# Order of the per-batch x1 loads and output stores in the sync engine's loop of mix_block

A Trainium2 kernel in raw Bass, reviewed for correctness before it was run.

## The reference

~~~python
import numpy as np
import jax
import jax.numpy as jnp
def _softmax(x, axis=-1):
    return jax.nn.softmax(x, axis=axis)
def _gelu(x):
    return jax.nn.gelu(x, approximate=True)
def _silu(x):
    return jax.nn.silu(x)
def _sigmoid(x):
    return jax.nn.sigmoid(x)
def _layernorm(x, axis=-1, eps=1e-05):
    m = jnp.mean(x, axis=axis, keepdims=True)
    v = jnp.var(x, axis=axis, keepdims=True)
    return (x - m) / jnp.sqrt(v + eps)
def _scatter_add(tgt, idx, src, axis=0):
    return tgt.at[idx].add(src)
def _segment_sum(src, seg, n):
    return jax.ops.segment_sum(src, seg, n)
kernel_name = 'mk_prb_d2_jaxref_r4_dcc29a'
def setup_inputs(seed: int=0):
    np.random.seed(seed)
    _w = jnp.asarray
    def _L0_attn_setup():
        import jax, jax.numpy as jnp
        import numpy as np
        NUM_HEADS = 16
        def _rope_tables(seq_len, head_dim, dtype):
            pos = jnp.arange(seq_len, dtype=jnp.float32)
            inv = jnp.power(10000.0, -2.0 * jnp.arange(head_dim // 2, dtype=jnp.float32) / head_dim)
            ang = pos[:, None] * inv[None, :]
            cos = jnp.repeat(jnp.cos(ang), 2, axis=-1).astype(dtype)
            sin = jnp.repeat(jnp.sin(ang), 2, axis=-1).astype(dtype)
            return (cos[None, None], sin[None, None])
        def _rotate_half_interleaved(x):
            x2 = jnp.stack([-x[..., 1::2], x[..., ::2]], axis=-1)
            return x2.reshape(x.shape)
        key = jax.random.key(seed)
        k0, k1, k2, k3 = jax.random.split(key, 4)
        B, N, C = (2, 512, 256)
        s = 1.0 / np.sqrt(C)
        return {'x': jax.random.normal(k0, (B, N, C), dtype=jnp.float32), 'Wq': jax.random.normal(k1, (C, C), dtype=jnp.float32) * s, 'Wk': jax.random.normal(k2, (C, C), dtype=jnp.float32) * s, 'Wv': jax.random.normal(k3, (C, C), dtype=jnp.float32) * s}
    _L0_attn_in = _L0_attn_setup()
    def _L0_ffn_setup():
        import jax, jax.numpy as jnp
        import numpy as np
        CAPACITY_FACTOR = 1.25
        key = jax.random.key(seed)
        k1, k2, k3, k4 = jax.random.split(key, 4)
        B, S, D, E, H = (2, 512, 256, 16, 1024)
        inputs = jax.random.normal(k1, (B, S, D), dtype=jnp.float32)
        gate_w = jax.random.normal(k2, (E, D), dtype=jnp.float32) / np.float32(np.sqrt(D))
        w1 = jax.random.normal(k3, (E, D, H), dtype=jnp.float32) / np.float32(np.sqrt(D))
        w2 = jax.random.normal(k4, (E, H, D), dtype=jnp.float32) / np.float32(np.sqrt(H))
        return {'inputs': inputs, 'gate_w': gate_w, 'w1': w1, 'w2': w2}
    _L0_ffn_in = _L0_ffn_setup()
    def _L1_attn_setup():
        import jax, jax.numpy as jnp
        import numpy as np
        D_MODEL = 256
        D_STATE = 16
        D_CONV = 4
        EXPAND = 2
        D_INNER = EXPAND * D_MODEL
        DT_RANK = D_MODEL // 16
        BATCH, SEQLEN = (2, 256)
        def _mamba_fwd(hidden_states, in_proj_w, conv1d_w, conv1d_b, x_proj_w, dt_proj_w, dt_proj_b, A_log, D_param, out_proj_w):
            Bsz, L, _ = hidden_states.shape
            xz = jnp.einsum('bld,ed->ble', hidden_states, in_proj_w)
            x, z = jnp.split(xz, 2, axis=-1)
            xc = jnp.transpose(x, (0, 2, 1))
            kern = conv1d_w[:, None, :]
            conv = jax.lax.conv_general_dilated(xc, kern, window_strides=(1,), padding=[(D_CONV - 1, 0)], dimension_numbers=('NCH', 'OIH', 'NCH'), feature_group_count=D_INNER)
            u = jax.nn.silu(conv + conv1d_b[None, :, None])
            ut = jnp.transpose(u, (0, 2, 1))
            x_dbl = jnp.einsum('bld,rd->blr', ut, x_proj_w)
            dt_low = x_dbl[..., :DT_RANK]
            B_var = x_dbl[..., DT_RANK:DT_RANK + D_STATE]
            C_var = x_dbl[..., DT_RANK + D_STATE:]
            delta = jax.nn.softplus(jnp.einsum('blr,dr->bld', dt_low, dt_proj_w) + dt_proj_b)
            A = -jnp.exp(A_log)
            dA = jnp.exp(delta[..., None] * A)
            dBu = delta[..., None] * B_var[:, :, None, :] * ut[..., None]
            def step(h, inp):
                da, dbu, c = inp
                h = da * h + dbu
                y = jnp.einsum('bdn,bn->bd', h, c)
                return (h, y)
            h0 = jnp.zeros((Bsz, D_INNER, D_STATE), dtype=hidden_states.dtype)
            _, ys = jax.lax.scan(step, h0, (jnp.moveaxis(dA, 1, 0), jnp.moveaxis(dBu, 1, 0), jnp.moveaxis(C_var, 1, 0)))
            y = jnp.moveaxis(ys, 0, 1)
            y = y + ut * D_param
            out_z = y * jax.nn.silu(z)
            return jnp.einsum('bld,ed->ble', out_z, out_proj_w)
        key = jax.random.key(seed)
        ks = jax.random.split(key, 9)
        f32 = jnp.float32
        hidden_states = jax.random.normal(ks[0], (BATCH, SEQLEN, D_MODEL), dtype=f32)
        in_proj_w = jax.random.normal(ks[1], (2 * D_INNER, D_MODEL), dtype=f32) * D_MODEL ** (-0.5)
        conv1d_w = jax.random.normal(ks[2], (D_INNER, D_CONV), dtype=f32) * D_CONV ** (-0.5)
        conv1d_b = jax.random.normal(ks[3], (D_INNER,), dtype=f32) * 0.1
        x_proj_w = jax.random.normal(ks[4], (DT_RANK + 2 * D_STATE, D_INNER), dtype=f32) * D_INNER ** (-0.5)
        dt_std = DT_RANK ** (-0.5)
        dt_proj_w = jax.random.uniform(ks[5], (D_INNER, DT_RANK), dtype=f32, minval=-dt_std, maxval=dt_std)
        dt_proj_b = jax.random.normal(ks[6], (D_INNER,), dtype=f32) * 0.1
        A_log = jnp.log(jnp.tile(jnp.arange(1, D_STATE + 1, dtype=f32), (D_INNER, 1)))
        D_param = jnp.ones((D_INNER,), dtype=f32)
        out_proj_w = jax.random.normal(ks[7], (D_MODEL, D_INNER), dtype=f32) * D_INNER ** (-0.5)
        return dict(hidden_states=hidden_states, in_proj_w=in_proj_w, conv1d_w=conv1d_w, conv1d_b=conv1d_b, x_proj_w=x_proj_w, dt_proj_w=dt_proj_w, dt_proj_b=dt_proj_b, A_log=A_log, D_param=D_param, out_proj_w=out_proj_w)
    _L1_attn_in = _L1_attn_setup()
    def _L1_ffn_setup():
        import jax, jax.numpy as jnp
        import numpy as np
        BLOCK_SIZE = 32
        FP6_E2M3_MAX = 7.5
        def _build_fp6_e2m3_grid():
            vals = set()
            for bits in range(64):
                s = bits >> 5 & 1
                e = bits >> 3 & 3
                m = bits & 7
                v = m / 8.0 if e == 0 else (1.0 + m / 8.0) * 2.0 ** (e - 1)
                vals.add(-v if s else v)
            return np.array(sorted(vals), dtype=np.float32)
        _GRID = jnp.asarray(_build_fp6_e2m3_grid())
        def _nearest_on_grid(x, grid):
            idx = jnp.clip(jnp.searchsorted(grid, x), 0, grid.shape[0] - 1)
            idx_lo = jnp.maximum(idx - 1, 0)
            v_hi = grid[idx]
            v_lo = grid[idx_lo]
            return jnp.where(jnp.abs(x - v_lo) <= jnp.abs(x - v_hi), v_lo, v_hi)
        def _mx_quantize(t, eps=1e-30):
            rows, K = t.shape
            blocks = t.reshape(rows, K // BLOCK_SIZE, BLOCK_SIZE)
            scales = jnp.maximum(jnp.max(jnp.abs(blocks), axis=-1) / FP6_E2M3_MAX, eps)
            q = _nearest_on_grid(blocks / scales[..., None], _GRID)
            return (q, scales)
        key = jax.random.key(seed)
        k1, k2, k3 = jax.random.split(key, 3)
        x = jax.random.normal(k1, (8, 2048, 256), dtype=jnp.float32)
        weight = jax.random.normal(k2, (256, 256), dtype=jnp.float32) * 0.02
        bias = jax.random.normal(k3, (256,), dtype=jnp.float32) * 0.02
        return {'x': x, 'weight': weight, 'bias': bias}
    _L1_ffn_in = _L1_ffn_setup()
    _d = {'L0_attn_x': _L0_attn_in['x'], 'L0_attn_Wq': _L0_attn_in['Wq'], 'L0_attn_Wk': _L0_attn_in['Wk'], 'L0_attn_Wv': _L0_attn_in['Wv'], 'L0_ffn_gate_w': _L0_ffn_in['gate_w'], 'L0_ffn_w1': _L0_ffn_in['w1'], 'L0_ffn_w2': _L0_ffn_in['w2'], 'L1_attn_in_proj_w': _L1_attn_in['in_proj_w'], 'L1_attn_conv1d_w': _L1_attn_in['conv1d_w'], 'L1_attn_conv1d_b': _L1_attn_in['conv1d_b'], 'L1_attn_x_proj_w': _L1_attn_in['x_proj_w'], 'L1_attn_dt_proj_w': _L1_attn_in['dt_proj_w'], 'L1_attn_dt_proj_b': _L1_attn_in['dt_proj_b'], 'L1_attn_A_log': _L1_attn_in['A_log'], 'L1_attn_D_param': _L1_attn_in['D_param'], 'L1_attn_out_proj_w': _L1_attn_in['out_proj_w'], 'L1_ffn_weight': _L1_ffn_in['weight'], 'L1_ffn_bias': _L1_ffn_in['bias']}
    _x0 = _d['L0_attn_x']
    _d['L0_attn_x'] = jax.random.normal(jax.random.fold_in(jax.random.key(seed), 1), (8, 512, 256), dtype=_x0.dtype)
    del _x0
    return _d
def reference(L0_attn_x, L0_attn_Wq, L0_attn_Wk, L0_attn_Wv, L0_ffn_gate_w, L0_ffn_w1, L0_ffn_w2, L1_attn_in_proj_w, L1_attn_conv1d_w, L1_attn_conv1d_b, L1_attn_x_proj_w, L1_attn_dt_proj_w, L1_attn_dt_proj_b, L1_attn_A_log, L1_attn_D_param, L1_attn_out_proj_w, L1_ffn_weight, L1_ffn_bias):
    def _L0_attn_ref(x, Wq, Wk, Wv):
        import jax, jax.numpy as jnp
        import numpy as np
        NUM_HEADS = 16
        def _rope_tables(seq_len, head_dim, dtype):
            pos = jnp.arange(seq_len, dtype=jnp.float32)
            inv = jnp.power(10000.0, -2.0 * jnp.arange(head_dim // 2, dtype=jnp.float32) / head_dim)
            ang = pos[:, None] * inv[None, :]
            cos = jnp.repeat(jnp.cos(ang), 2, axis=-1).astype(dtype)
            sin = jnp.repeat(jnp.sin(ang), 2, axis=-1).astype(dtype)
            return (cos[None, None], sin[None, None])
        def _rotate_half_interleaved(x):
            x2 = jnp.stack([-x[..., 1::2], x[..., ::2]], axis=-1)
            return x2.reshape(x.shape)
        B, N, C = x.shape
        H = NUM_HEADS
        D = C // H
        scale = D ** (-0.5)
        def heads(y):
            return y.reshape(B, N, H, D).transpose(0, 2, 1, 3)
        q = heads(x @ Wq.T)
        k = heads(x @ Wk.T)
        v = heads(x @ Wv.T)
        cos, sin = _rope_tables(N, D, x.dtype)
        q = q * cos + _rotate_half_interleaved(q) * sin
        k = k * cos + _rotate_half_interleaved(k) * sin
        attn = jnp.einsum('bhnd,bhmd->bhnm', q, k) * scale
        attn = jax.nn.softmax(attn, axis=-1)
        out = jnp.einsum('bhnm,bhmd->bhnd', attn, v)
        return out.transpose(0, 2, 1, 3).reshape(B, N, C)
    def _L0_ffn_ref(inputs, gate_w, w1, w2):
        import jax, jax.numpy as jnp
        import numpy as np
        CAPACITY_FACTOR = 1.25
        orig_shape = inputs.shape
        D = orig_shape[-1]
        tokens = inputs.reshape(-1, D)
        T = tokens.shape[0]
        E = gate_w.shape[0]
        C = int(CAPACITY_FACTOR * T / E)
        logits = tokens @ gate_w.T
        probs = jax.nn.softmax(logits, axis=-1)
        expert_idx = jnp.argmax(probs, axis=-1)
        mask = jax.nn.one_hot(expert_idx, E, dtype=jnp.int32)
        locations = jnp.cumsum(mask, axis=0) - 1
        mask = mask * (locations < C)
        loc_oh = jax.nn.one_hot(locations, C, dtype=probs.dtype)
        sec_mask = mask[:, :, None].astype(probs.dtype) * loc_oh
        combine_weights = probs[:, :, None] * sec_mask
        dispatch = jnp.einsum('tec,td->ecd', sec_mask, tokens)
        h = jax.nn.relu(jnp.einsum('ecd,edh->ech', dispatch, w1))
        expert_out = jnp.einsum('ech,ehd->ecd', h, w2)
        ans = jnp.einsum('tec,ecd->td', combine_weights, expert_out)
        return ans.reshape(orig_shape)
    def _L1_attn_ref(hidden_states, in_proj_w, conv1d_w, conv1d_b, x_proj_w, dt_proj_w, dt_proj_b, A_log, D_param, out_proj_w):
        import jax, jax.numpy as jnp
        import numpy as np
        D_MODEL = 256
        D_STATE = 16
        D_CONV = 4
        EXPAND = 2
        D_INNER = EXPAND * D_MODEL
        DT_RANK = D_MODEL // 16
        BATCH, SEQLEN = (2, 256)
        def _mamba_fwd(hidden_states, in_proj_w, conv1d_w, conv1d_b, x_proj_w, dt_proj_w, dt_proj_b, A_log, D_param, out_proj_w):
            Bsz, L, _ = hidden_states.shape
            xz = jnp.einsum('bld,ed->ble', hidden_states, in_proj_w)
            x, z = jnp.split(xz, 2, axis=-1)
            xc = jnp.transpose(x, (0, 2, 1))
            kern = conv1d_w[:, None, :]
            conv = jax.lax.conv_general_dilated(xc, kern, window_strides=(1,), padding=[(D_CONV - 1, 0)], dimension_numbers=('NCH', 'OIH', 'NCH'), feature_group_count=D_INNER)
            u = jax.nn.silu(conv + conv1d_b[None, :, None])
            ut = jnp.transpose(u, (0, 2, 1))
            x_dbl = jnp.einsum('bld,rd->blr', ut, x_proj_w)
            dt_low = x_dbl[..., :DT_RANK]
            B_var = x_dbl[..., DT_RANK:DT_RANK + D_STATE]
            C_var = x_dbl[..., DT_RANK + D_STATE:]
            delta = jax.nn.softplus(jnp.einsum('blr,dr->bld', dt_low, dt_proj_w) + dt_proj_b)
            A = -jnp.exp(A_log)
            dA = jnp.exp(delta[..., None] * A)
            dBu = delta[..., None] * B_var[:, :, None, :] * ut[..., None]
            def step(h, inp):
                da, dbu, c = inp
                h = da * h + dbu
                y = jnp.einsum('bdn,bn->bd', h, c)
                return (h, y)
            h0 = jnp.zeros((Bsz, D_INNER, D_STATE), dtype=hidden_states.dtype)
            _, ys = jax.lax.scan(step, h0, (jnp.moveaxis(dA, 1, 0), jnp.moveaxis(dBu, 1, 0), jnp.moveaxis(C_var, 1, 0)))
            y = jnp.moveaxis(ys, 0, 1)
            y = y + ut * D_param
            out_z = y * jax.nn.silu(z)
            return jnp.einsum('bld,ed->ble', out_z, out_proj_w)
        return _mamba_fwd(hidden_states, in_proj_w, conv1d_w, conv1d_b, x_proj_w, dt_proj_w, dt_proj_b, A_log, D_param, out_proj_w)
    def _L1_ffn_ref(x, weight, bias):
        import jax, jax.numpy as jnp
        import numpy as np
        BLOCK_SIZE = 32
        FP6_E2M3_MAX = 7.5
        def _build_fp6_e2m3_grid():
            vals = set()
            for bits in range(64):
                s = bits >> 5 & 1
                e = bits >> 3 & 3
                m = bits & 7
                v = m / 8.0 if e == 0 else (1.0 + m / 8.0) * 2.0 ** (e - 1)
                vals.add(-v if s else v)
            return np.array(sorted(vals), dtype=np.float32)
        _GRID = jnp.asarray(_build_fp6_e2m3_grid())
        def _nearest_on_grid(x, grid):
            idx = jnp.clip(jnp.searchsorted(grid, x), 0, grid.shape[0] - 1)
            idx_lo = jnp.maximum(idx - 1, 0)
            v_hi = grid[idx]
            v_lo = grid[idx_lo]
            return jnp.where(jnp.abs(x - v_lo) <= jnp.abs(x - v_hi), v_lo, v_hi)
        def _mx_quantize(t, eps=1e-30):
            rows, K = t.shape
            blocks = t.reshape(rows, K // BLOCK_SIZE, BLOCK_SIZE)
            scales = jnp.maximum(jnp.max(jnp.abs(blocks), axis=-1) / FP6_E2M3_MAX, eps)
            q = _nearest_on_grid(blocks / scales[..., None], _GRID)
            return (q, scales)
        batch_shape = x.shape[:-1]
        in_features = x.shape[-1]
        x2 = x.astype(jnp.float32).reshape(-1, in_features)
        w2 = weight.astype(jnp.float32)
        xq, xs = _mx_quantize(x2)
        wq, ws = _mx_quantize(w2)
        xd = (xq * xs[..., None]).reshape(x2.shape)
        wd = (wq * ws[..., None]).reshape(w2.shape)
        out = xd @ wd.T + bias
        return out.reshape(*batch_shape, -1)
    x = L0_attn_x
    xn = _layernorm(x, axis=-1)
    x = x + _L0_attn_ref(xn, L0_attn_Wq, L0_attn_Wk, L0_attn_Wv) + _L0_ffn_ref(xn, L0_ffn_gate_w, L0_ffn_w1, L0_ffn_w2)
    xn = _layernorm(x, axis=-1)
    x = x + _L1_attn_ref(xn, L1_attn_in_proj_w, L1_attn_conv1d_w, L1_attn_conv1d_b, L1_attn_x_proj_w, L1_attn_dt_proj_w, L1_attn_dt_proj_b, L1_attn_A_log, L1_attn_D_param, L1_attn_out_proj_w) + _L1_ffn_ref(xn, L1_ffn_weight, L1_ffn_bias)
    return x
_drawn_inputs = setup_inputs
def setup_inputs(seed=0):
    import zlib
    import numpy as np
    out = dict(_drawn_inputs(seed))
    spreads = {'L1_attn_D_param': (1.0, 0.2)}
    factors = {'L1_ffn_bias': 3.714}
    for name, (base, spread) in spreads.items():
        noise = np.random.default_rng([zlib.crc32(name.encode()), seed]).standard_normal(out[name].shape)
        drawn = base * np.exp(spread * noise) if base else spread * noise
        out[name] = jnp.asarray(drawn.astype(out[name].dtype))
    for name, factor in factors.items():
        out[name] = (out[name] * factor).astype(out[name].dtype)
    return out
~~~

## The kernel before

This version passed the check below.

Parts that the change does not touch are left out, as marked.

~~~python
from contextlib import ExitStack
import concourse.bass as bass
from concourse import mybir
F32 = mybir.dt.float32
BF16 = mybir.dt.bfloat16
I32 = mybir.dt.int32
U32 = mybir.dt.uint32
ALU = mybir.AluOpType
ACT = mybir.ActivationFunctionType
AX = mybir.AxisListType
P = 128
BATCH, SEQ, DM = 8, 512, 256
TT = SEQ // P
NT = BATCH * TT
KD = DM // P
HEADS, HD = 16, 16
GH = 4
GROUPS = HEADS // GH
VW = 32
EXPERTS, HID = 16, 1024
HC = HID // P
CAP = int(1.25 * BATCH * SEQ / EXPERTS)
SLOTS = EXPERTS * CAP
SLOT_TILES = [(0, P), (P, P), (2 * P, CAP - 2 * P)]
DI = 512
DC = DI // P
NS = 16
DTR = 16
TAPS = 4
NG = 4
EPS = 1e-5
SCALE = HD ** -0.5
QB = 32
NBLK = DM // QB
GRID_MAX = 7.5
K_PARTS = [0, 1, 2, 0, 1, 0]
Q_PARTS = [0, 0, 0, 1, 1, 2]
STACK = HD * len(K_PARTS)
MROWS = 3
def route_block(nc, io, sb):
    with ExitStack() as ctx:
        def buf(name, shape, dt=F32):
            return ctx.enter_context(nc.sbuf_tensor(name, shape, dt))
        def sem(name):
            return ctx.enter_context(nc.semaphore(name))
# ... lines 46 to 68 left out
        xt_ps = ctx.enter_context(nc.psum_tensor("xt_ps1", [P, KD, SEQ], F32))
        lg_ps = ctx.enter_context(nc.psum_tensor("lg_ps", [P, TT, EXPERTS], F32))
        cum_ps = ctx.enter_context(nc.psum_tensor("cum_ps", [P, NT, EXPERTS], F32))
        tot_ps = ctx.enter_context(nc.psum_tensor("tot_ps", [P, NT, EXPERTS], F32))
# ... lines 73 to 228 left out
def attend_block(nc, io, sb):
    with ExitStack() as ctx:
        def buf(name, shape, dt=F32):
            return ctx.enter_context(nc.sbuf_tensor(name, shape, dt))
        def sem(name):
            return ctx.enter_context(nc.semaphore(name))
# ... lines 235 to 261 left out
        ps = ctx.enter_context(nc.psum_tensor("ps2", [P, 8, SEQ], F32))
# ... lines 263 to 298 left out
        ST = [0, 2]
        S0 = 4
        PV = 6
        TURN = 7
        QK = [(0, 1), (2, 3), (6, 7), (4, 5)]
        V0 = 0
        ROWS = [2, 0]
        HIDE = [6, 2]
        E_OUT = [(4, 5), (6, 3)]
        STEPS = 2 * TT
        ALL = GROUPS * STEPS
        LOOK = 14
        PB = 4
        TILES = len(SLOT_TILES)
# ... lines 313 to 574 left out
                    pe.wait_ge(rope_done, b * 4 + 3)
                    for h in range(HC):
                        hide(0, h)
                    pe.wait_ge(rope_done, b * 4 + 4)
                    for j in range(TILES):
                        expert_out(0, j)
                    pe.wait_ge(stacked, (b + 1) * 16 * 2 * len(K_PARTS))
                    pe.wait_ge(v_copied, b * 2 + 2)
                    pe.wait_ge(e_copied, (2 * b + 1) * TILES)
                    for n in range(LOOK):
                        scores(n, 0)
                        scores(n, 1)
                        if n == 0:
                            turn_rows(1)
                        elif n <= HC:
                            hide(1, n - 1)
                        elif n <= HC + TILES:
                            expert_out(1, n - HC - 1)
                        if n == STEPS + 1:
                            turn_maxima(0)
                    pe.wait_ge(e_copied, (2 * b + 2) * TILES)
                    for n in range(ALL):
                        scores_t(n)
                        if n + LOOK < ALL:
                            scores(n + LOOK, 0)
                        if n:
                            weigh(n - 1)
                        g, s = n // STEPS, n % STEPS
                        if g and s == 1:
                            turn_values(g - 1)
                        if n + LOOK < ALL:
                            scores(n + LOOK, 1)
                        ahead = n + LOOK - 1
                        if ahead % STEPS == 0 and ahead // STEPS in range(2, GROUPS + 1):
                            turn_maxima(ahead // STEPS - 1)
                    weigh(ALL - 1)
                    turn_values(GROUPS - 1)
def mix_block(nc, io, sb):
    with ExitStack() as ctx:
        def buf(name, shape, dt=F32):
            return ctx.enter_context(nc.sbuf_tensor(name, shape, dt))
        def sem(name):
            return ctx.enter_context(nc.semaphore(name))
        in_w = buf("in_w", [P, KD, 2 * DI])
        conv_w = buf("conv_w", [P, DC, TAPS])
        conv_b = buf("conv_b", [P, DC, 1])
        x_w = buf("x_w", [P, DC, 2 * NS + DTR])
        dt_w = buf("dt_w", [DTR, DI])
        dt_b = buf("dt_b", [P, DC, 1])
        a_neg = buf("a_neg", [P, DC, NS])
        d_par = buf("d_par", [P, DC, 1])
        d_diag = buf("d_diag", [P, DC, P])
        out_w = buf("out_w", [P, DC, DM])
        fw_t = buf("fw_t", [P, KD, DM])
        bias = buf("bias", [P, DM])
        pick = buf("pick", [3 * 2 * NS, 2 * NS, P], BF16)
        neg_half = buf("neg_half", [P, TT])
        slot_cur = buf("slot_cur", [P, TT], I32)
        gate_cur = buf("gate_cur", [P, TT])
        e_rows = buf("e_rows", [P, TT, DM])
        x2 = buf("x2", [P, TT, DM])
        res = buf("res", [P, 2, TT, DM])
        stats = buf("stats3", [P, TT, 6])
        moments = buf("moments3", [P, TT, 2])
        rstd = buf("rstd3", [P, TT])
        xn = buf("xn3", [P, TT, DM])
        xn_t = buf("xn_t3", [P, 2, KD, SEQ])
        x_pad = buf("x_pad", [P, DC, TAPS - 1 + SEQ])
        u = buf("u", [P, DC, SEQ])
        sz = buf("sz", [P, DC, SEQ])
        bc_mid = buf("bc_mid", [2 * NS, SEQ], BF16)
        bc_parts = buf("bc_parts", [3 * 2 * NS, 2, SEQ], BF16)
        dt_low = buf("dt_low", [DTR, SEQ])
        delta = buf("delta", [P, 2, DC, SEQ])
        du = buf("du", [P, 2, DC, SEQ])
        bc = buf("bc", [P, 2, 2, NG, SEQ])
        decay = buf("decay", [P, 2, NG, SEQ])
        work = buf("work3", [P, 4, NG, SEQ])
        absmax = buf("absmax", [P, TT * NBLK])
        inv_scale = buf("inv_scale", [P, TT * NBLK])
        quant_t = buf("quant_t", [P, 2, KD, SEQ])
        ps = ctx.enter_context(nc.psum_tensor("ps3", [P, 8, SEQ], F32))
        SPREAD, TURN = 4, 6
        bc_rest = e_rows[0:2 * NS, 0:SEQ // DM, :].rearrange("p t d -> p (t d)")
        const_loaded = sem("const_loaded3")
        a_ready = sem("a_ready")
        diag_ready = sem("diag_ready")
        set_up = sem("set_up3")
        w_quant = sem("w_quant")
        w_turned = sem("w_turned")
        w_copied = sem("w_copied")
        slot_ready = sem("slot_ready")
        e_gathered = sem("e_gathered")
        x1_loaded = sem("x1_loaded")
        x2_ready = sem("x2_ready")
        var_ready = sem("var_ready")
        rstd_ready = sem("rstd_ready3")
        xn_ready = sem("xn_ready3")
        res_ready = sem("res_ready")
        xt_done = sem("xt_done3")
        xt_copied = sem("xt_copied3")
        in_done = sem("in_done")
        in_taken = sem("in_taken")
        conv_done = sem("conv_done")
        u_ready = sem("u_ready")
        xp_done = sem("xp_done")
        bc_split = sem("bc_split")
        dt_copied = sem("dt_copied")
        dt_done = sem("dt_done")
        dt_taken = sem("dt_taken")
        log_ready = sem("log_ready")
        delta_ready = sem("delta_ready")
        z_done = sem("z_done")
        z_taken = sem("z_taken")
        sz_ready = sem("sz_ready")
        bc_done = sem("bc_done")
        bc_ready = sem("bc_ready")
        decay_ready = sem("decay_ready")
        drive_ready = sem("drive_ready")
        state_ready = sem("state_ready")
        read_ready = sem("read_ready")
        summed = sem("summed")
        y_ready = sem("y_ready")
        quant_ready = sem("quant_ready")
        quant_turned = sem("quant_turned")
        quant_copied = sem("quant_copied")
        out_done = sem("out_done")
        out_ready = sem("out_ready")
        out_stored = sem("out_stored")
        CONSTS = 11
        PIECES = NS // NG * DC
        UNITS = PIECES
        HALVES = 2
        def run(eng, step):
            step(0, lambda K, k: k, True, False)
            with eng.Fori(0, (BATCH - 2) // 2) as i:
                step(1, lambda K, k: i * (2 * K) + (K + k), False, False)
                step(0, lambda K, k: i * (2 * K) + (2 * K + k), False, False)
            step(1, lambda K, k: (BATCH - 1) * K + k, False, True)
        def after(at):
            return lambda K, k: at(K, K + k)
        def before(at):
            return lambda K, k: at(K, k - K)
        FIRST = lambda K, k: k
        FINAL = lambda K, k: (BATCH - 1) * K + k
        def quantise(dve, k, tiles):
            cols = tiles * DM
            t = xn[:, 0:tiles, :]
            blk = t.rearrange("p t (n c) -> p (t n) c", c=QB)
            n = tiles * NBLK
            halves = t.rearrange("p (h t) c -> p h (t c)", h=2)
            scr = x_pad[:, 0:2, TAPS - 1:TAPS - 1 + cols // 2]
            amax, rec = absmax[:, 0:n], inv_scale[:, 0:n]
            wide = [P, n, QB]
            if k:
                dve.drain()
            if k == 0:
                nc.vector.tensor_reduce(amax, blk, AX.X, ALU.max, apply_absolute_value=True)
            elif k == 1:
                nc.vector.tensor_scalar(amax, amax, 1.0 / GRID_MAX, 1e-30, ALU.mult, ALU.max)
            elif k == 2:
                nc.vector.reciprocal(rec, amax)
            elif k == 3:
                nc.vector.tensor_tensor(blk, blk, rec.unsqueeze(2).broadcast_to(wide), ALU.mult)
            elif k == 4:
                nc.vector.tensor_scalar(scr.bitcast(I32), halves.bitcast(I32), 0x7F800000, None, ALU.bitwise_and)
            elif k == 5:
                nc.vector.tensor_scalar(scr, scr, 1.0, 4.0, ALU.max, ALU.min)
            elif k == 6:
                nc.vector.scalar_tensor_tensor(halves, scr, -2.0 ** -22, halves, ALU.mult, ALU.add)
            elif k == 7:
                nc.vector.scalar_tensor_tensor(halves, scr, 1.5 * 2.0 ** 20, halves, ALU.mult, ALU.add)
            elif k == 8:
                nc.vector.scalar_tensor_tensor(halves, scr, -1.5 * 2.0 ** 20, halves, ALU.mult, ALU.add)
            else:
                return nc.vector.tensor_tensor(blk, blk, amax.unsqueeze(2).broadcast_to(wide), ALU.mult)
        QUANT_STEPS = 10
        with nc.Block() as block:
            @block.sync
            def _(sp):
                for dst, src in ((in_w[:, :, :], io["in_proj_t"].rearrange("(k p) c -> p k c", p=P)),
                                 (conv_w[:, :, :], io["conv_w"]), (conv_b[:, :, :], io["conv_b"]),
                                 (x_w[:, :, :], io["x_proj_t"]), (dt_w[:, :], io["dt_proj_t"]), (dt_b[:, :, :], io["dt_b"]),
                                 (a_neg[:, :, :], io["a_log"]), (d_par[:, :, :], io["d_param"]), (out_w[:, :, :], io["out_proj_t"]),
                                 (xn[:, 0:2, :], io["fw"].rearrange("(t p) c -> p t c", p=P)),
                                 (bias[:, :], io["fbias"].broadcast_to([P, DM]))):
                    sp.dma_start(dst, src).then_inc(const_loaded, 16)
                sp.dma_start(x2[:, :, :], io["x1"][0]).then_inc(x1_loaded, 16)
                def load(b, src):
                    sp.wait_ge(xn_ready, b(1, 1))
                    sp.wait_ge(res_ready, b(1, 1))
                    sp.dma_start(x2[:, :, :], src).then_inc(x1_loaded, 16)
                def store(b, par, dst):
                    sp.wait_ge(out_ready, b(HALVES, HALVES))
                    sp.dma_start(dst.rearrange("(t p) c -> p t c", p=P), res[:, par, :, :]).then_inc(out_stored, 16)
                load(FIRST, io["x1"][1])
                later = io["x1"][2:].rearrange("(i j) p t d -> i j p t d", j=2)
                outs = io["out"].rearrange("(i j) s d -> i j s d", j=2)
                with sp.Fori(0, (BATCH - 2) // 2) as i:
                    for j in range(2):
                        load(lambda K, k: i * (2 * K) + ((1 + j) * K + k), later[i, j])
                        store(lambda K, k: i * (2 * K) + (j * K + k), j, outs[i, j])
                store(before(FINAL), 0, io["out"][BATCH - 2])
                store(FINAL, 1, io["out"][BATCH - 1])
                sp.wait_ge(out_stored, BATCH * 16)
            @block.gpsimd
            def _(pool):
                nc.gpsimd.memset(pick[:, :, :], 0.0)
                pool.drain()
                nc.gpsimd.memset(neg_half[:, :], -0.5)
                pool.drain()
                nc.gpsimd.memset(x_pad[:, :, 0:TAPS - 1], 0.0)
                pool.drain()
                nc.gpsimd.memset(decay[:, :, :, 0:1], 0.0)
                pool.drain()
                for part in range(3):
                    pool.drain()
                    s = nc.gpsimd.affine_select(out=pick[:, :, :], in_=pick[:, :, :], compare_op=ALU.not_equal, fill=1.0,
                                                base=-part * 2 * NS, pattern=[[-1, 2 * NS], [0, P]], channel_multiplier=1)
                s.then_inc(set_up, 1)
                def gather(f, first):
                    if not first:
                        pool.wait_ge(x2_ready, f(1, 0))
                    nc.gpsimd.tensor_copy(slot_cur[:, :], sb["slot"][:, bass.ds(f(TT, 0), TT)])
                    nc.gpsimd.tensor_copy(gate_cur[:, :], sb["gate"][:, bass.ds(f(TT, 0), TT)]).then_inc(slot_ready, 1)
                    pool.drain()
                    for t in range(TT):
                        nc.gpsimd.indirect_dma_start(e_rows[:, t, :], None, io["expert_out"],
                                                     bass.IndirectOffsetOnAxis(slot_cur[:, t:t + 1].bitcast(U32), 0)).then_inc(e_gathered, 16)
                def root(f):
                    pool.wait_ge(var_ready, f(1, 1))
                    nc.gpsimd.tensor_tensor(rstd[:, :], rstd[:, :], neg_half[:, :], ALU.pow).then_inc(rstd_ready, 1)
                def add_bias(f, par, stored):
                    if stored:
                        pool.wait_ge(out_stored, f(16, -16))
                    pool.wait_ge(x2_ready, f(1, 1))
                    nc.gpsimd.tensor_tensor(res[:, par, :, :], x2[:, :, :], bias[:, :].unsqueeze(1).broadcast_to([P, TT, DM]),
                                            ALU.add).then_inc(res_ready, 1)
                def scale_input(f, par):
                    pool.wait_ge(delta_ready, f(1, 1))
                    nc.gpsimd.tensor_tensor(du[:, par, :, :], delta[:, par, :, :], u[:, :, :], ALU.mult)
                    pool.drain()
                def step(par, at, first, last):
                    f = after(at)
                    for n in range(PIECES):
                        g, c = n // DC, n % DC
                        if c == 0:
                            pool.wait_ge(bc_ready, at(UNITS, 4 * g + 2))
                        if n >= 4 or not first:
                            pool.wait_ge(summed, at(PIECES, n - 3))
                        nc.gpsimd.tensor_tensor(work[:, n % 4, :, :], bc[:, g % 2, 0, :, :],
                                                du[:, par, c, :].unsqueeze(1).broadcast_to([P, NG, SEQ]), ALU.mult).then_inc(drive_ready, 1)
                        if last:
                            continue
                        if n == 0:
                            gather(f, False)
                        elif n == 5:
                            root(f)
                        elif n == 12:
                            add_bias(f, 1 - par, not first)
                        elif n == 15:
                            scale_input(f, 1 - par)
                gather(FIRST, True)
                pool.wait_ge(const_loaded, (CONSTS) * 16)
                root(FIRST)
                add_bias(FIRST, 0, False)
                scale_input(FIRST, 0)
                run(pool, step)
            @block.scalar
            def _(act):
                act.wait_ge(const_loaded, CONSTS * 16)
                nc.scalar.activation(a_neg[:, :, :], a_neg[:, :, :], ACT.Exp)
                act.drain()
                nc.scalar.activation(a_neg[:, :, :], a_neg[:, :, :], ACT.Copy, scale=-1.0).then_inc(a_ready, 1)
                for c in range(DC):
                    e = nc.scalar.activation(d_diag[:, c, :], sb["ident"][:, :], ACT.Copy, scale=d_par[:, c, :])
                e.then_inc(diag_ready, 1)
                for k in range(KD):
                    act.wait_ge(w_turned, k + 1)
                    nc.scalar.activation(fw_t[:, k, :], ps[:, TURN + k, 0:DM], ACT.Copy).then_inc(w_copied, 1)
                act.wait_ge(set_up, 1)
                act.drain()
                def copy_turned(f, par):
                    for k in range(KD):
                        act.wait_ge(xt_done, f(KD, k + 1))
                        nc.scalar.activation(xn_t[:, par, k, :], ps[:, TURN + k, :], ACT.Copy).then_inc(xt_copied, 1)
                def take_x(f, c):
                    act.wait_ge(in_done, f(DC, c + 1))
                    bank = ps[:, TURN + c % 2, :]
                    nc.scalar.activation(x_pad[:, c, TAPS - 1:], bank, ACT.Copy)
                    nc.scalar.activation(u[:, c, :], bank, ACT.Identity, scale=conv_w[:, c, TAPS - 1:TAPS],
                                         bias=conv_b[:, c, :]).then_inc(in_taken, 1)
                def silu_u(f):
                    act.wait_ge(conv_done, f(DC, DC))
                    nc.scalar.activation(u[:, :, :], u[:, :, :], ACT.Silu).then_inc(u_ready, 1)
                def copy_dt(f):
                    act.wait_ge(xp_done, f(1, 1))
                    nc.scalar.activation(dt_low[:, :], ps[2 * NS:2 * NS + DTR, TURN, :], ACT.Copy).then_inc(dt_copied, 1)
                def take_dt(f, par, c):
                    act.wait_ge(dt_done, f(DC, c + 1))
                    nc.scalar.activation(delta[:, par, c, :], ps[:, TURN + 1 - c % 2, :], ACT.Identity, bias=dt_b[:, c, :]).then_inc(dt_taken, 1)
                def log_part(par):
                    act.drain()
                    nc.scalar.activation(du[:, par, :, :], delta[:, par, :, :], ACT.Abs)
                    act.drain()
                    nc.scalar.activation(du[:, par, :, :], du[:, par, :, :], ACT.Exp, scale=-1.0)
                    act.drain()
                    nc.scalar.activation(du[:, par, :, :], du[:, par, :, :], ACT.Ln, bias=1.0).then_inc(log_ready, 1)
                def copy_unit(at, n, first):
                    g, i = n // 4, n % 4
                    act.wait_ge(bc_done, at(UNITS, n + 1))
                    if g >= 2 or not first:
                        act.wait_ge(read_ready if i >= 2 else drive_ready, at(PIECES, 4 * (g - 1)))
                    nc.scalar.activation(bc[:, g % 2, i // 2, 2 * (i % 2):2 * (i % 2) + 2, :], ps[:, SPREAD:SPREAD + 2, :],
                                         ACT.Copy).then_inc(bc_ready, 1)
                def copy_quant(at, par):
                    for k in range(KD):
                        act.wait_ge(quant_turned, at(KD, k + 1))
                        nc.scalar.activation(quant_t[:, par, k, :], ps[:, TURN + k, :], ACT.Copy).then_inc(quant_copied, 1)
                def take_z(at, c):
                    act.wait_ge(z_done, at(DC, c + 1))
                    nc.scalar.activation(sz[:, c, :], ps[:, TURN + 1 - c % 2, :], ACT.Copy).then_inc(z_taken, 1)
                def step(par, at, first, last):
                    f = after(at)
                    for n in range(PIECES):
                        g, c = n // DC, n % DC
                        if n == 0:
                            act.wait_ge(delta_ready, at(1, 1))
                        if n >= 2 or not first:
                            act.wait_ge(state_ready, at(PIECES, n - 1))
                        for j in range(NG):
                            e = nc.scalar.activation(decay[:, n % 2, j, 1:], delta[:, par, c, 1:], ACT.Exp,
                                                     scale=a_neg[:, c, g * NG + j:g * NG + j + 1])
                        e.then_inc(decay_ready, 1)
                        if n + 3 < UNITS:
                            copy_unit(at, n + 3, first)
                        elif not last:
                            copy_unit(f, n + 3 - UNITS, False)
                        if n == 3:
                            copy_quant(at, par)
                        if n == 13:
                            if not first:
                                act.wait_ge(out_done, at(HALVES, 0))
                            for k in range(2):
                                take_z(at, k)
                        elif n == 14:
                            for k in range(2, DC):
                                take_z(at, k)
                            act.drain()
                            nc.scalar.activation(sz[:, :, :], sz[:, :, :], ACT.Silu).then_inc(sz_ready, 1)
                        if last:
                            continue
                        if n == 5:
                            copy_turned(f, 1 - par)
                        elif n in (6, 7):
                            if n == 6:
                                act.wait_ge(quant_turned, at(KD, KD))
                            take_x(f, 2 * n - 12)
                            take_x(f, 2 * n - 11)
                        elif n == 10:
                            silu_u(f)
                        elif n == 11:
                            copy_dt(f)
                        elif n == 12:
                            for k in range(DC):
                                take_dt(f, 1 - par, k)
                            log_part(1 - par)
                copy_turned(FIRST, 0)
                for c in range(DC):
                    take_x(FIRST, c)
                silu_u(FIRST)
                copy_dt(FIRST)
                for c in range(DC):
                    take_dt(FIRST, 0, c)
                log_part(0)
                for n in range(3):
                    copy_unit(FIRST, n, True)
                run(act, step)
            @block.vector
            def _(dve):
                def add_experts(f):
                    dve.wait_ge(slot_ready, f(1, 1))
                    dve.wait_ge(x1_loaded, f(16, 16))
                    dve.wait_ge(e_gathered, f(TT * 16, TT * 16))
                    for t in range(TT):
                        r = nc.vector.scalar_tensor_tensor(x2[:, t, :], e_rows[:, t, :], gate_cur[:, t:t + 1], x2[:, t, :],
                                                           ALU.mult, ALU.add)
                    r.then_inc(x2_ready, 1)
                    dve.drain()
                    for t in range(TT):
                        nc.vector.bn_stats(stats[:, t, :], x2[:, t, :])
                def variance():
                    dve.drain()
                    for t in range(TT):
                        nc.vector.bn_aggr(moments[:, t, :], stats[:, t, :])
                    dve.drain()
                    nc.vector.tensor_scalar(rstd[:, :], moments[:, :, 1], EPS, None, ALU.add).then_inc(var_ready, 1)
                def normalise(f):
                    dve.wait_ge(rstd_ready, f(1, 1))
                    for t in range(TT):
                        r = nc.vector.tensor_scalar(xn[:, t, :], x2[:, t, :], moments[:, t, 0:1], rstd[:, t:t + 1],
                                                    ALU.subtract, ALU.mult)
# ... lines 977 to 1218 left out
_INS = ["x", "attn_w", "cos", "sin", "gate_t", "w1", "w2", "in_proj_t", "conv_w", "conv_b", "x_proj_t", "dt_proj_t",
        "dt_b", "a_log", "d_param", "out_proj_t", "fw", "fbias", "ident", "tri", "rev"]
def layer_kernel(nc, io):
    io["dispatch"] = nc.dram_tensor("dispatch", (SLOTS, DM), F32, kind="Internal").ap()
    io["expert_out"] = nc.dram_tensor("expert_out", (SLOTS + P, DM), F32, kind="Internal").ap()
    io["parts"] = nc.dram_tensor("qk_parts", (3, 4, P, SEQ), BF16, kind="Internal").ap()
    io["maxima"] = nc.dram_tensor("maxima", (MROWS * GH, SEQ), BF16, kind="Internal").ap()
    io["x1"] = nc.dram_tensor("x1", (BATCH, P, TT, DM), F32, kind="Internal").ap()
    with ExitStack() as ctx:
        sb = {
            "ident": ctx.enter_context(nc.sbuf_tensor("ident_sb", [P, P], F32)),
            "slot": ctx.enter_context(nc.sbuf_tensor("slot_sb", [P, NT], I32)),
            "gate": ctx.enter_context(nc.sbuf_tensor("gate_sb", [P, NT], F32)),
        }
        with nc.sbuf_tensor("xn_sb", [P, NT, DM], F32) as xn:
# ... lines 1234 to 1237 left out
def layout(inputs):
# ... lines 1239 to 1245 left out
    cos = np.tile(np.repeat(np.cos(ang), 2, axis=-1).T, (P // HD, 1))
    sin = np.tile(np.repeat(np.sin(ang), 2, axis=-1).T, (P // HD, 1))
    sin = sin * np.where(np.arange(P) % 2 == 0, -1.0, 1.0)[:, None]
    chan = lambda a: np.ascontiguousarray(a.reshape(DC, P, -1).transpose(1, 0, 2))
    order = np.concatenate([np.arange(DTR, DTR + 2 * NS), np.arange(DTR)])
    return {
# ... lines 1252 to 1260 left out
        "rev": np.tile(EXPERTS - np.arange(EXPERTS, dtype=np.float32), (P, 1)),
    }
def kernel(**inputs):
# ... lines 1264 to 1268 left out
    io = {k: nc.dram_tensor(f"in_{k}", arrays[f"in_{k}"].shape, mybir.dt.from_np(arrays[f"in_{k}"].dtype),
                            kind="ExternalInput").ap() for k in _INS}
    io["out"] = nc.dram_tensor("out_0", (BATCH, SEQ, DM), F32, kind="ExternalOutput").ap()
# ... lines 1272 to 1275 left out
~~~

## The change

The sync engine streams the second layer: it brings the next batch's `x1` tile into `x2` and writes each finished `res` half-buffer to `out`. The change issues each trip's output store ahead of the prefetch of the batch two places on. Finished results then leave before the queue turns to the next input. The waits guarding both transfers, their addresses and their semaphore increments stay as they were.

~~~diff
--- before.py
+++ after.py
@@ -771,10 +771,10 @@
                 later = io["x1"][2:].rearrange("(i j) p t d -> i j p t d", j=2)
                 outs = io["out"].rearrange("(i j) s d -> i j s d", j=2)
                 with sp.Fori(0, (BATCH - 2) // 2) as i:
                     for j in range(2):
+                        store(lambda K, k: i * (2 * K) + (j * K + k), j, outs[i, j])
                         load(lambda K, k: i * (2 * K) + ((1 + j) * K + k), later[i, j])
-                        store(lambda K, k: i * (2 * K) + (j * K + k), j, outs[i, j])
                 store(before(FINAL), 0, io["out"][BATCH - 2])
                 store(FINAL, 1, io["out"][BATCH - 1])
                 sp.wait_ge(out_stored, BATCH * 16)
             @block.gpsimd
~~~

## The check

The check is the build for the chip, then a run in the instruction-level simulator with its race detector on. The run must end, and the outputs must be finite and agree with the reference within bounds. The ways it can end:

A. it passes
B. a data race: two accesses to the same memory (SBUF, PSUM or DRAM) that nothing orders, a PSUM bank conflict among them
C. a semaphore race: a wait that different increments can meet, or an increment or clear that is not ordered with a wait and can change what the wait sees
D. deadlock or hang: instructions wait on each other for ever, whether the build finds the cycle, the simulator stops, or the run times out
E. NaN or inf turns up in an output or on the way
F. wrong values: finite, but they differ from the reference by more than the check allows
G. a read of memory that was never written or still holds another tile's data, or an access out of bounds
H. the build refuses the kernel: no space, an operand or instruction that the hardware rules do not allow, or a check of the builder such as low-precision accumulation
I. the chip stops the program with an error

## The review, before the run

Only the order of two calls on the sync queue changes. The risk is therefore head-of-line blocking: a wait on this queue holds back everything behind it. As the Trainium skill's DMA page says, a DMA's semaphore wait is taken on the issuing sequencer before dispatch.

**Values.** Let m = 2i + j.
- `store` waits `out_ready >= 2(m+1)`, so batch m must be fully added into `res`.
- `load` waits `xn_ready >= m+2` and `res_ready >= m+2`, then fetches `x1[m+2]`.
- Old order: load m+2, store m. New order: store m, load m+2.

**When each is possible.** In step m the engines run the pieces of batch m and prepare batch m+1 through `f = after(at)`.
- `add_bias(f, ...)` at n == 12 of step m raises `res_ready` to m+2. The old load of `x1[m+2]` could therefore start late in step m, ahead of its use.
- The output of batch m belongs to step m+1. ScalarE at n == 13 waits `out_done, at(HALVES, 0)`, which covers the previous batch. Pool at n == 12 waits `out_stored, f(16, -16)` = 16 × the step number, which again covers the previous batch.
- Step m+1 also needs `x1[m+2]`, because `add_experts(f)` waits `x1_loaded, f(16, 16)`, which is 16(m+3).

**Possible cycle, at step 1.** `add_experts` for batch 2 needs `x1_loaded >= 48`, the third load. That load now stands behind store 0, which needs `out_ready >= 2`. VectorE presumably raises `out_ready` when it adds the projection into `res`, within step 1. If that add follows `add_experts` in VectorE's in-order stream, VectorE waits for SP and SP waits for VectorE.

**Which comes first on VectorE.** That code is left out, so the visible engines must place it.
- `add_experts` is early. Pool gathers at n == 0 and blocks in `root(f)` at n == 5 on `var_ready`. ScalarE blocks at n == 5 in `copy_turned(f, ...)`. So `add_experts` and `variance` must run by about n = 3 to 5.
- The output add looks later. `quant_t` has two parities, although batch m's copy is written at n == 3 of step m and used by its output matmul in step m+1. One buffer would do if that matmul ran before n == 3, and SBUF is nearly full.
- Banks `TURN` and `TURN + 1` are taken at n = 3, 5, 6, 7 and 11 to 14. The open window after n == 3 is about n = 8 to 10.
- `add_bias` sits at n == 12 although `x2` is ready near n = 4, which fits a store that completes after that window.
- The counter-case is an output in n = 0 to 2, right after y is formed. The add would then precede `add_experts`, and the swap would cost only prefetch time.

The first reading fits the buffers better. Pool would then stop at `root`, ScalarE at `copy_turned`, and nothing else could raise `out_ready`.

**Checked and safe.**
- Step 0 needs only `x1[1]`, loaded by `load(FIRST, io["x1"][1])` before the loop, so the first step is unaffected.
- Counts: 2 + 6 loads and 6 + 2 stores, so `out_stored` still reaches `BATCH * 16`.
- Overwriting `x2`: the load keeps both waits, on normalise and on `add_bias`, so no race opens.
- Reuse of `res`: Pool still waits `out_stored` before rewriting a parity, and stores still wait `out_ready`.
- Addresses `later[i, j]` and `outs[i, j]` and parity `j` are unchanged.
- Numerics, dtypes, SBUF size and PSUM use are untouched. No new instruction form appears for the build to refuse.
- The tail stores for batches 6 and 7 follow all loads, as before.

**Least trust:** `store(...)` standing ahead of `load(...)` inside `for j in range(2)`. An output that the next step produces now gates an input that the same step consumes.

Chances: A 22%, B 1%, C 1%, D 74%, E 0.5%, F 0.5%, G 0.5%, H 0.5%, I 0%.

Forecast: D.

## The result

The version deadlocked.

~~~text
DeadlockException: Deadlock detected!
simulate(): machine quiescent with 26 timeline(s) still parked — deadlock:
  core 0 I-2579: parked on SemWait { wait: SyncWait { sync_type: semaphore, id: 167, ant_name: Some("var_ready"), wait_mode: sem_ge_reg, wait_value: None, wait_reg: Some("Pool_tmp_2576") }, receive_overhead_ns: 35 }
  core 0 I-2581: parked on DeviceAcquire { device: Engine { engine: Pool, component: WAIT_STAGE }, role: OTHER, parts: DeviceParts { mask: 65535, mode: 0 } }
  core 0 I-3080: parked on SemWait { wait: SyncWait { sync_type: semaphore, id: 191, ant_name: Some("state_ready"), wait_mode: sem_ge_reg, wait_value: None, wait_reg: Some("Activation_tmp_3014") }, receive_overhead_ns: 8 }
  core 0 I-3081: parked on DeviceAcquire { device: Engine { engine: Activation, component: WAIT_STAGE }, role: OTHER, parts: DeviceParts { mask: 65535, mode: 0 } }
  core 0 I-3082: parked on DeviceAcquire { device: Engine { engine: Activation, component: WAIT_STAGE }, role: OTHER, parts: DeviceParts { mask: 65535, mode: 0 } }
  core 0 I-3083: parked on DeviceAcquire { device: Engine { engine: Activation, component: WAIT_STAGE }, role: OTHER, parts: DeviceParts { mask: 65535, mode: 0 } }
  core 0 I-3085: parked on DeviceAcquire { device: Engine { engine: Activation, component: WAIT_STAGE }, role: OTHER, parts: DeviceParts { mask: 65535, mode: 0 } }
  core 0 I-4815: parked on DeviceAcquire { device: Engine { engine: PE, component: WAIT_STAGE }, role: OTHER, parts: DeviceParts { mask: 65535, mode: 0 } }
  core 0 I-4815: parked on SemWait { wait: SyncWait { sync_type: semaphore, id: 192, ant_name: Some("read_ready"), wait_mode: sem_ge_reg, wait_value: None, wait_reg: Some("PE_tmp_4812") }, receive_overhead_ns: 29 }
  core 0 I-4816: parked on DeviceAcquire { device: Engine { engine: PE, component: WAIT_STAGE }, role: OTHER, parts: DeviceParts { mask: 65535, mode: 0 } }
  core 0 I-4817: parked on DeviceAcquire { device: Engine { engine: PE, component: WAIT_STAGE }, role: OTHER, parts: DeviceParts { mask: 65535, mode: 0 } }
  core 0 I-4818: parked on DeviceAcquire { device: Engine { engine: PE, component: WAIT_STAGE }, role: OTHER, parts: DeviceParts { mask: 65535, mode: 0 } }
  core 0 I-4820: parked on DeviceAcquire { device: Engine { engine: PE, component: WAIT_STAGE }, role: OTHER, parts: DeviceParts { mask: 65535, mode: 0 } }
  core 0 I-5636: parked on SemWait { wait: SyncWait { sync_type: semaphore, id: 199, ant_name: Some("out_ready"), wait_mode: sem_ge_reg, wait_value: None, wait_reg: Some("SP_tmp_2368") }, receive_overhead_ns: 0 }
[cut]
~~~

## The repair

A later version passed the same check. Against the failing version:

~~~diff
--- before.py
+++ after.py
@@ -761,27 +761,32 @@
                     sp.dma_start(dst, src).then_inc(const_loaded, 16)
                 sp.dma_start(x2[:, :, :], io["x1"][0]).then_inc(x1_loaded, 16)
                 def load(b, src):
                     sp.wait_ge(xn_ready, b(1, 1))
                     sp.wait_ge(res_ready, b(1, 1))
                     sp.dma_start(x2[:, :, :], src).then_inc(x1_loaded, 16)
                 def store(b, par, dst):
                     sp.wait_ge(out_ready, b(HALVES, HALVES))
                     sp.dma_start(dst.rearrange("(t p) c -> p t c", p=P), res[:, par, :, :]).then_inc(out_stored, 16)
+                at = lambda b: lambda K, k: b * K + k
                 load(FIRST, io["x1"][1])
-                later = io["x1"][2:].rearrange("(i j) p t d -> i j p t d", j=2)
+                load(at(1), io["x1"][2])
+                pairs = (BATCH - 3) // 2
+                later = io["x1"][3:3 + 2 * pairs].rearrange("(i j) p t d -> i j p t d", j=2)
                 outs = io["out"].rearrange("(i j) s d -> i j s d", j=2)
-                with sp.Fori(0, (BATCH - 2) // 2) as i:
+                with sp.Fori(0, pairs) as i:
                     for j in range(2):
                         store(lambda K, k: i * (2 * K) + (j * K + k), j, outs[i, j])
-                        load(lambda K, k: i * (2 * K) + ((1 + j) * K + k), later[i, j])
-                store(before(FINAL), 0, io["out"][BATCH - 2])
-                store(FINAL, 1, io["out"][BATCH - 1])
+                        load(lambda K, k: i * (2 * K) + ((2 + j) * K + k), later[i, j])
+                for b in range(2 * pairs, BATCH):
+                    store(at(b), b % 2, io["out"][b])
+                    if b + 3 < BATCH:
+                        load(at(b + 2), io["x1"][b + 3])
                 sp.wait_ge(out_stored, BATCH * 16)
             @block.gpsimd
             def _(pool):
                 nc.gpsimd.memset(pick[:, :, :], 0.0)
                 pool.drain()
                 nc.gpsimd.memset(neg_half[:, :], -0.5)
                 pool.drain()
                 nc.gpsimd.memset(x_pad[:, :, 0:TAPS - 1], 0.0)
                 pool.drain()
~~~

## Why

**The fault.** The change places `store(lambda K, k: i * (2 * K) + (j * K + k), j, outs[i, j])` ahead of `load(lambda K, k: i * (2 * K) + ((1 + j) * K + k), later[i, j])`. With m = 2i + j, the sync queue now asks for `out_ready >= 2(m + 1)` before it may issue the load of `x1[m + 2]`.

**Order on each engine, first trip (i = 0, j = 0).**
- Sync: the loads of `x1[0]` and `x1[1]`, then store 0 (`out_ready >= 2`), then the load of `x1[2]`. Up to store 0, `x1_loaded` can reach only 32.
- VectorE, step 1: `add_experts(f)` waits `dve.wait_ge(x1_loaded, f(16, 16))`, which is 16·1 + 16 + 16 = 48. The add that raises `out_ready` to 2 comes later in VectorE's stream. That code is left out, so this placement is inferred below.

The sync queue therefore waits for a later VectorE instruction, and VectorE waits for a later sync instruction.

**How the message fits.**
- SP is parked on `out_ready` with `sem_ge_reg`. The stores after the loop have constant wait values, so this is a store inside the `Fori`.
- Pool is parked on `var_ready`, which on that engine only `root` waits for. The register form puts it in a looped step, at n == 5.
- Pool passed `gather(f, False)` at n == 0 of that step, so `slot_ready` was raised and the gathers were issued. Of the three waits in `add_experts`, that leaves `x1_loaded` as the one that cannot be met.
- ScalarE on `state_ready` and PE on `read_ready` fit a VectorE that stopped in the early pieces of the scan.
- `out_ready` was still short with Pool at n == 5. This agrees with an output add that follows `add_experts`.

**In the passing version** the load of `x1[2]` stood first. It needs `xn_ready >= 2` and `res_ready >= 2`. `add_bias(f, 1 - par, not first)` raises the latter in step 0.

**The repair.** `load(at(1), io["x1"][2])` ahead of the loop is the cure. The load in the loop then becomes `x1[m + 3]`, with waits of m + 3.
- The issue sequence is now L1, L2, S0, L3, S1, L4, S2, L5, S3, L6, S4, L7, S5, S6, S7. This is exactly the sequence of the version that passed first, with the same wait values. It is that order written as a rotated loop, not a silenced check.
- A store ahead of its paired load is now harmless. The load of `x1[m + 3]` needs `res_ready >= m + 3`. Pool raises that in step m + 1 only after `pool.wait_ge(out_stored, f(16, -16))`, which is 16(m + 1), so store m has already landed.

`pairs`, the slice `io["x1"][3:3 + 2 * pairs]`, the index `(2 + j) * K + k` and the tail loop over `b` are what the rotation requires. Two pairs give stores 0–3 and loads 3–6, and the tail adds load 7 and stores 4–7. In total there are 8 loads and 8 stores, as before. Writing the last stores with `at(b)` in place of `before(FINAL)` and `FINAL` changes no value.

**Not settled.** The printout is cut before any VectorE line, so the wait on `x1_loaded` is not seen directly. The registers' values are not printed. That the hang falls in step 1, on store 0, rests on the count above.

## On a chip

The same hang should occur on a chip. The Trainium skill's DMA page says that a DMA's semaphore wait is taken on the issuing sequencer before dispatch, and its page on debugging hangs names unsatisfiable semaphore waits as a cause, with a timeout as the result. No chip run is shown.

## The review in hindsight

The review named the cycle and the letter. The deciding step was to set `x1_loaded >= 48` in step 1 against the new queue order: "That load now stands behind store 0, which needs `out_ready >= 2`."

It then saw that everything hung on the order inside VectorE's hidden code. It kept the opposite reading open as a "counter-case" and weighed it by buffers and banks. The run rules that case out as described: an add placed before `add_experts` would have let store 0 go.

One detail was off. The review put ScalarE at `copy_turned`, whereas the tool shows it on `state_ready`. At n == 5 of a looped step that wait stands ahead of `copy_turned`, and a stalled VectorE may be expected to stop the scan's states too. Pool at `root` was right. The estimate of n = 8 to 10 for the output is not confirmed; the run shows only that it had not happened when VectorE stopped.

## What to carry to other kernels

When two transfers on one in-order queue change places, each wait of the first becomes a wait of the second. Write down in which step each awaited value is raised and in which step the second transfer's data is needed. If the raise comes after that need in the consumer's own stream, the swap is a deadlock, even with every wait value and count unchanged. To put a store ahead of a load in a loop body, peel the loads that the consumer needs first (here one) in front of the loop and check that the flattened issue sequence is still the one that works.
